# Moving the hi/lo key and query stacking to interleaved channel layouts, with per-key-step DMAs for keys and block-diagonal DMAs for queries

A Trainium2 kernel in raw Bass, reviewed for correctness before it was run.

## The reference

~~~python
import numpy as np
import jax
import jax.numpy as jnp
def _softmax(x, axis=-1):
    return jax.nn.softmax(x, axis=axis)
def _gelu(x):
    return jax.nn.gelu(x, approximate=True)
def _silu(x):
    return jax.nn.silu(x)
def _sigmoid(x):
    return jax.nn.sigmoid(x)
def _layernorm(x, axis=-1, eps=1e-05):
    m = jnp.mean(x, axis=axis, keepdims=True)
    v = jnp.var(x, axis=axis, keepdims=True)
    return (x - m) / jnp.sqrt(v + eps)
def _scatter_add(tgt, idx, src, axis=0):
    return tgt.at[idx].add(src)
def _segment_sum(src, seg, n):
    return jax.ops.segment_sum(src, seg, n)
kernel_name = 'mk_xattn_ffn_d1_seqx_r8_c1285b'
def setup_inputs(seed: int=0):
    np.random.seed(seed)
    _w = jnp.asarray
    def _rec_inputs():
        import jax
        import jax.numpy as jnp
        _rk = jax.random.key(seed)
        x = -0.0002928 + 1 * jax.random.normal(jax.random.fold_in(_rk, 1), (32, 100, 128), jnp.float32)
        _lenS = 100 - jax.random.randint(jax.random.fold_in(_rk, 7), (32,), 0, max(1, 100 // 4) + 1, jnp.int32)
        _lenS2 = 1444 - jax.random.randint(jax.random.fold_in(_rk, 8), (32,), 0, max(1, 1444 // 4) + 1, jnp.int32)
        _ctx_1024P = jax.random.normal(jax.random.fold_in(_rk, 11), (32, 16, 128), jnp.float32)
        _ctx_1024c = jax.random.dirichlet(jax.random.fold_in(_rk, 511), 0.3 * jnp.ones((16,), jnp.float32), (32, 1444))
        _ctx_1024t = jnp.einsum('bsk,bkd->bsd', _ctx_1024c, _ctx_1024P)
        _ctx_1024t = _ctx_1024t * jax.lax.rsqrt(jnp.mean(jnp.square(_ctx_1024t)) + 1e-12) * 0.953939
        ctx_1024 = -1.39393e-06 + 0.999914 * (_ctx_1024t + 0.3 * jax.random.normal(jax.random.fold_in(_rk, 611), (32, 1444, 128), jnp.float32))
        _validS = jnp.arange(100)[None, :] < _lenS[:, None]
        _validS2 = jnp.arange(1444)[None, :] < _lenS2[:, None]
        _causal = jnp.tril(jnp.ones((100, 100), dtype=bool))
        mask_BxS_bf1 = jnp.ones((32, 100), dtype=bool)
        return (x, ctx_1024, mask_BxS_bf1)
    x, ctx_1024, mask_BxS_bf1 = _rec_inputs()
    def _L0_xattn_setup():
        import jax, jax.numpy as jnp
        import numpy as np
        NUM_HEADS = 16
        TOKEN_DIM = 128
        D_HEAD = TOKEN_DIM // NUM_HEADS
        def masked_softmax(scores, mask):
            scores = jnp.clip(scores, -50.0, 50.0)
            exp_scores = jnp.exp(scores)
            if mask is not None:
                exp_scores = jnp.where(mask, exp_scores, 0.0)
            denom = jnp.sum(exp_scores, axis=-1, keepdims=True)
            denom = jnp.where(denom <= 0.0, 1.0, denom)
            return exp_scores / denom
        key = jax.random.key(seed)
        ks = jax.random.split(key, 8)
        B, Sq, Sk = (2, 256, 256)
        scale = 1.0 / np.sqrt(TOKEN_DIM)
        return {'Q': jax.random.normal(ks[0], (B, Sq, TOKEN_DIM), dtype=jnp.float32), 'K': jax.random.normal(ks[1], (B, Sk, TOKEN_DIM), dtype=jnp.float32), 'V': jax.random.normal(ks[2], (B, Sk, TOKEN_DIM), dtype=jnp.float32), 'mask': jnp.ones((B, Sq), dtype=bool), 'W_q': jax.random.normal(ks[3], (TOKEN_DIM, TOKEN_DIM), dtype=jnp.float32) * scale, 'W_k': jax.random.normal(ks[4], (TOKEN_DIM, TOKEN_DIM), dtype=jnp.float32) * scale, 'W_v': jax.random.normal(ks[5], (TOKEN_DIM, TOKEN_DIM), dtype=jnp.float32) * scale, 'W_o': jax.random.normal(ks[6], (TOKEN_DIM, TOKEN_DIM), dtype=jnp.float32) * scale}
    _L0_xattn_all = _L0_xattn_setup()
    _L0_xattn_in = {k: v for k, v in _L0_xattn_all.items() if k in ('W_q', 'W_k', 'W_v', 'W_o')}
    del _L0_xattn_all
    def _L0_ffn_setup():
        import jax, jax.numpy as jnp
        import numpy as np
        TOP_K = 2
        key = jax.random.key(seed)
        k1, k2, k3, k4 = jax.random.split(key, 4)
        B, N, D, E, F = (4, 256, 128, 8, 512)
        x = jax.random.normal(k1, (B, N, D), dtype=jnp.float32)
        gate_w = jax.random.normal(k2, (D, E), dtype=jnp.float32) * D ** (-0.5)
        w1 = jax.random.normal(k3, (E, D, F), dtype=jnp.float32) * D ** (-0.5)
        w2 = jax.random.normal(k4, (E, F, D), dtype=jnp.float32) * F ** (-0.5)
        return {'x': x, 'gate_w': gate_w, 'w1': w1, 'w2': w2}
    _L0_ffn_all = _L0_ffn_setup()
    _L0_ffn_in = {k: v for k, v in _L0_ffn_all.items() if k in ('gate_w', 'w1', 'w2')}
    del _L0_ffn_all
    return {'x': x, 'ctx_1024': ctx_1024, 'mask_BxS_bf1': mask_BxS_bf1, 'L0_xattn_W_q': _L0_xattn_in['W_q'], 'L0_xattn_W_k': _L0_xattn_in['W_k'], 'L0_xattn_W_v': _L0_xattn_in['W_v'], 'L0_xattn_W_o': _L0_xattn_in['W_o'], 'L0_ffn_gate_w': _L0_ffn_in['gate_w'], 'L0_ffn_w1': _L0_ffn_in['w1'], 'L0_ffn_w2': _L0_ffn_in['w2']}
def reference(x, ctx_1024, mask_BxS_bf1, L0_xattn_W_q, L0_xattn_W_k, L0_xattn_W_v, L0_xattn_W_o, L0_ffn_gate_w, L0_ffn_w1, L0_ffn_w2):
    import jax
    import jax.numpy as jnp
    def _L0_xattn_ref(Q, K, V, mask, W_q, W_k, W_v, W_o):
        import jax, jax.numpy as jnp
        import numpy as np
        NUM_HEADS = 16
        TOKEN_DIM = 128
        D_HEAD = TOKEN_DIM // NUM_HEADS
        def masked_softmax(scores, mask):
            scores = jnp.clip(scores, -50.0, 50.0)
            exp_scores = jnp.exp(scores)
            if mask is not None:
                exp_scores = jnp.where(mask, exp_scores, 0.0)
            denom = jnp.sum(exp_scores, axis=-1, keepdims=True)
            denom = jnp.where(denom <= 0.0, 1.0, denom)
            return exp_scores / denom
        B = Q.shape[0]
        q = (Q @ W_q.T).reshape(B, -1, NUM_HEADS, D_HEAD).transpose(0, 2, 1, 3)
        k = (K @ W_k.T).reshape(B, -1, NUM_HEADS, D_HEAD).transpose(0, 2, 1, 3)
        v = (V @ W_v.T).reshape(B, -1, NUM_HEADS, D_HEAD).transpose(0, 2, 1, 3)
        scores = jnp.einsum('bhqd,bhkd->bhqk', q, k) / np.sqrt(D_HEAD)
        m = mask[:, None, :, None] if mask is not None else None
        attn = masked_softmax(scores, m)
        out = jnp.einsum('bhqk,bhkd->bhqd', attn, v)
        out = out.transpose(0, 2, 1, 3).reshape(B, -1, NUM_HEADS * D_HEAD)
        return out @ W_o.T
    def _L0_ffn_ref(x, gate_w, w1, w2):
        import jax, jax.numpy as jnp
        import numpy as np
        TOP_K = 2
        E = gate_w.shape[-1]
        gate_logits = jnp.einsum('bnd,de->bne', x, gate_w)
        gate_probs = jax.nn.softmax(gate_logits, axis=-1)
        top_k_probs, top_k_idx = jax.lax.top_k(gate_probs, TOP_K)
        top_k_weights = top_k_probs / jnp.sum(top_k_probs, axis=-1, keepdims=True)
        comb = jnp.sum(jax.nn.one_hot(top_k_idx, E, dtype=x.dtype) * top_k_weights[..., None], axis=2)
        h = jax.nn.gelu(jnp.einsum('bnd,edf->benf', x, w1))
        expert_out = jnp.einsum('benf,efd->bend', h, w2)
        output = jnp.einsum('bne,bend->bnd', comb, expert_out)
        return output
    x = x + _L0_xattn_ref(_layernorm(x, axis=-1), ctx_1024, ctx_1024, mask_BxS_bf1, L0_xattn_W_q, L0_xattn_W_k, L0_xattn_W_v, L0_xattn_W_o)
    x = x + _L0_ffn_ref(_layernorm(x, axis=-1), L0_ffn_gate_w, L0_ffn_w1, L0_ffn_w2)
    return x
_drawn_inputs = setup_inputs
def setup_inputs(seed=0):
    import zlib
    import numpy as np
    out = dict(_drawn_inputs(seed))
    spreads = {}
    factors = {}
    for name, (base, spread) in spreads.items():
        noise = np.random.default_rng([zlib.crc32(name.encode()), seed]).standard_normal(out[name].shape)
        drawn = base * np.exp(spread * noise) if base else spread * noise
        out[name] = jnp.asarray(drawn.astype(out[name].dtype))
    for name, factor in factors.items():
        out[name] = (out[name] * factor).astype(out[name].dtype)
    return out
~~~

## The kernel before

This version passed the check below.

Parts that the change does not touch are left out, as marked.

~~~python
from contextlib import ExitStack
import math
import numpy as np
import concourse.bass as bass
from concourse import mybir
F32 = mybir.dt.float32
F32R = mybir.dt.float32r
U8 = mybir.dt.uint8
U32 = mybir.dt.uint32
I32 = mybir.dt.int32
ALU = mybir.AluOpType
ACT = mybir.ActivationFunctionType
AX = mybir.AxisListType
P = 128
HEADS = 16
EPS = 1e-5
CLIP = 50.0
TOP = 2
def xattn_moe(nc, x, ctx, mask, W_q, W_k, W_v, W_o, gate_w, w1, w2, out):
    B, SQ, D = x.shape
    SK = ctx.shape[1]
    E, _, F = w1.shape
    DH = D // HEADS
    TILES = -(-SK // P)
    FULL = SK // P
    TAIL = SK - FULL * P
    GROUPS = 4
    HG = HEADS // GROUPS
    GQ = HG * SQ
    PAIRS = HEADS // 2
    VW = 2 * DH + 1
    PQ = 2 * SQ
    CB = 3
    CHUNKS = TILES * GROUPS // CB
    RING = 8
    LAST_CHUNK = [(t * GROUPS + GROUPS - 1) // CB for t in range(TILES)]
    HALVES = 2 * TILES
    LAG = 2
    HALF_AT = [4 * (h // 6) + LAG + (2, 2, 2, 4, 4, 4)[h % 6] for h in range(HALVES)]
    KC = 4
    KSTEPS = TILES // KC
    KEY_COLS = [slice(k * KC * P, min((k + 1) * KC * P, SK)) for k in range(KSTEPS)]
    KEYS = [cols.stop - cols.start for cols in KEY_COLS]
    SCALE = 1.0 / math.sqrt(DH)
    LOW, HIGH = float(np.exp(np.float32(-CLIP))), float(np.exp(np.float32(CLIP)))
    KD = 16 * 4 * GROUPS
    QB = 4
    NQ = QB * SQ
    QSTEPS = B // QB
    DVE_NORMS = 4
    FC = F // P
    CAP = B * SQ
    ROW = D + 2
    TOKEN, HOME, WEIGHT = 0, D, D + 1
    NB = 8
    YCHUNKS = 8
    YB = B // YCHUNKS
    YPOOL = YB // 4
    NOWHERE = 1 << 20
    NT = (TOP * B * SQ + E * (P - 1)) // P
    assert (NT - 1) % NB == 0 and CAP % P == 0
    assert CHUNKS == 16 and TILES == 12 and B % 2 == 0 and D == P
    PREPARE = [("query", 0)]
# ... lines 64 to 66 left out
    FINISH = [("heads", 0), ("queries", 0), ("project", 0), ("tokens", 0), ("gate", 0), ("rank", 0)]
    STEPS = (PREPARE[1:7] + FINISH[:3] + PREPARE[:1] + PREPARE[7:8] + FINISH[3:5] + PREPARE[8:] + FINISH[5:])
    IN_LAST = [s in FINISH for s in STEPS]
    ALONE = PREPARE[7:9] + PREPARE[:1] + PREPARE[9:]
    FIRST_STEPS = [s if s in PREPARE else ("norm", QSTEPS - len(FINISH) + FINISH.index(s)) for s in STEPS]
    assert len(STEPS) == CHUNKS and QSTEPS - len(FINISH) == 2
    PROJECTED, GATED = STEPS.index(("project", 0)), STEPS.index(("gate", 0))
    def scratch_step(b, c):
        if isinstance(b, int) and b == B - 1:
            c = sum(IN_LAST[:c])
        return len(STEPS) * b + len(ALONE) + c
    def planned(b, c):
        if isinstance(b, int) and b == 0:
            return FIRST_STEPS[c]
# ... lines 81 to 83 left out
    def last_tile(c):
        return (c * CB + CB - 1) // GROUPS
    def later(b, least=1):
        return not isinstance(b, int) or b >= least
    def carry_wait(engine, told):
        engine.sem_inc(told, 1)
    es = ExitStack()
    with es:
        def sb(name, shape, dt=F32):
            return es.enter_context(nc.sbuf_tensor(name, shape, dt))
        def ps(name, shape):
            return es.enter_context(nc.psum_tensor(name, shape, F32))
        def sem(name):
            return es.enter_context(nc.semaphore(name))
# ... lines 98 to 100 left out
        rstd = sb("rstd", [SQ, B])
        half = sb("half", [SQ, B])
        mask_u8 = sb("mask_u8", [B, SQ], U8)
        mask_rows = sb("mask_rows", [B, SQ])
        mask_f = sb("mask_f", [SQ, B])
        w_turned = sb("w_turned", [P, 4, P])
        wq_rep = sb("wq_rep", [P, GROUPS, 4, HG * DH])
        q_parts = sb("q_parts", [P, GROUPS, SQ], F32R)
        own_head = sb("own_head", [P, 4, HG])
        head_mask = sb("head_mask", [P, HG])
        q_stack = [sb(f"q_stack{p}", [P, GROUPS, HG, SQ], F32R) for p in range(2)]
        xT_and_ctx = sb("xT_and_ctx", [P, B * SQ + TILES * D])
        xT = xT_and_ctx[:, 0:B * SQ]
        ctx_nat = [xT_and_ctx[:, B * SQ:].rearrange("p (t d) -> p t d", d=D),
                   sb("ctx_nat1", [P, TILES, D])[:]]
        w1_sb = xT_and_ctx[:, 0:E * F].rearrange("p (e f) -> p e f", e=E)
        ctxT = sb("ctxT", [P, TILES * P])
# ... lines 118 to 187 left out
        expert_rows = nc.dram_tensor("expert_rows", [E * CAP + P, ROW], F32, kind="Internal").ap()
        outputs = nc.dram_tensor("expert_outputs", [TOP * B * SQ, D], F32, kind="Internal").ap()
# ... lines 190 to 209 left out
        normed_ready = sem("normed_ready")
        w_in_psum = sem("w_in_psum")
        w_turned_ready = sem("w_turned_ready")
        xT_in_psum = sem("xT_in_psum")
        xT_ready = sem("xT_ready")
        wq_rep_ready = sem("wq_rep_ready")
        own_head_step = sem("own_head_step")
        head_mask_ready = sem("head_mask_ready")
        q_hi_ready = sem("q_hi_ready")
        q_stacked = sem("q_stacked")
        ctx_loaded = [sem(f"ctx_loaded{p}") for p in range(2)]
        scratch_filled = sem("scratch_filled")
        scratch_emptied = sem("scratch_emptied")
        k_hi_ready = sem("k_hi_ready")
        k_split = sem("k_split")
        q_split = sem("q_split")
        k_stacked = sem("k_stacked")
        scores_ready = sem("scores_ready")
        exp_ready = sem("exp_ready")
        probs_ready = sem("probs_ready")
        pv_done = sem("pv_done")
        o_taken = sem("o_taken")
        rden_ready = sem("rden_ready")
# ... lines 233 to 284 left out
        WQ, WK, WV, WO = range(4)
# ... lines 286 to 296 left out
        def _(sp):
# ... lines 298 to 307 left out
            for h in range(2):
                part = slice(0, QB) if h == 0 else slice(QB, B)
                sp.dma_start(x_all[:, part, :], x[part].rearrange("b q d -> q b d")).then_inc(x_loaded[h], 16)
            load_ctx(1, 1)
            sp.dma_start(gate_sb[:], gate_w).then_inc(gate_loaded, 16)
            def fill_rows(b):
                if later(b):
                    sp.wait_ge(rows_filled, 16 * b)
                sp.dma_start(expert_rows[0:E * CAP, :].rearrange("(e r) c -> r e c", e=E)[bass.ds(b * SQ, SQ)],
                             fill[0:SQ, :].unsqueeze(1).broadcast_to([SQ, E, ROW])).then_inc(rows_filled, 16)
            def stack_keys(p):
                R = HG * DH
                for t, part in enumerate((k_hi, k_lo, k_hi, k_lo)):
                    for g in range(GROUPS):
                        sp.dma_start(k_stack[p][t * R:(t + 1) * R, g, :].bitcast(F32),
                                     part[g * R:(g + 1) * R, :].bitcast(F32)).then_inc(k_stacked, 16)
            sp.wait_ge(cleared, 3)
            sp.wait_ge(k_split, KSTEPS)
            stack_keys(0)
            sp.wait_ge(fill_step, 2)
            sp.dma_start(expert_rows[E * CAP:E * CAP + P, :], fill[:]).then_inc(spare_rows_filled, 16)
            fill_rows(0)
            def during(b, p):
                if later(b):
                    sp.wait_ge(scores_ready, CHUNKS * b)
                    carry_wait(sp, sp_passed)
                if not (isinstance(b, int) and b + 2 >= B):
                    sp.wait_ge(scratch_filled, scratch_step(b, 0))
                    load_ctx(b + 2, p)
                fill_rows(b + 1)
                sp.wait_ge(k_split, KSTEPS * (b + 2))
                stack_keys(1 - p)
            during(0, 0)
            during(1, 1)
            with sp.Fori(1, B // 2 - 1) as i:
                during(2 * i, 0)
                during(2 * i + 1, 1)
            during(B - 2, 0)
            sp.wait_ge(scratch_filled, scratch_step(B - 2, STEPS.index(("query", 0))) + 1)
            sp.dma_start(w1_sb, w1.rearrange("e d f -> d e f")).then_inc(w_experts_loaded, 16)
            for e in range(E):
# ... lines 349 to 379 left out
        def _(pool):
            for padded in (ctxT[:], k_hi[:].bitcast(F32), k_lo[:].bitcast(F32)):
                nc.gpsimd.memset(padded[:, SK:TILES * P], 0.0).then_inc(cleared, 1)
            nc.gpsimd.memset(half[:], -0.5).then_inc(half_ready, 1)
            for p in range(2):
                nc.gpsimd.memset(v_ones[p][:, 0:FULL, :, 2 * DH], 1.0).then_inc(cleared, 1)
                nc.gpsimd.memset(v_ones[p][:, FULL, :, 2 * DH], 0.0).then_inc(cleared, 1)
            pool.wait_ge(cleared, 7)
            for p in range(2):
                nc.gpsimd.memset(v_ones[p][0:TAIL, FULL, :, 2 * DH], 1.0).then_inc(cleared, 1)
            nc.gpsimd.memset(ident[:], 0.0).then_inc(ident_ready, 1)
            pool.wait_ge(ident_ready, 1)
            nc.gpsimd.affine_select(out=ident[:], in_=ident[:], compare_op=ALU.not_equal, fill=1.0,
                                    base=0, pattern=[[-1, P]], channel_multiplier=1).then_inc(ident_ready, 1)
            nc.gpsimd.memset(own_head[:], 1.0).then_inc(own_head_step, 1)
            pool.wait_ge(own_head_step, 1)
            nc.gpsimd.affine_select(out=own_head[:], in_=own_head[:], compare_op=ALU.is_ge, fill=0.0, base=0,
                                    pattern=[[-HG * DH, 4], [-DH, HG]], channel_multiplier=1
                                    ).then_inc(own_head_step, 1)
            pool.wait_ge(own_head_step, 2)
            nc.gpsimd.affine_select(out=own_head[:], in_=own_head[:], compare_op=ALU.is_ge, fill=0.0, base=DH - 1,
                                    pattern=[[HG * DH, 4], [DH, HG]], channel_multiplier=-1
                                    ).then_inc(own_head_step, 1)
            pool.wait_ge(half_ready, 1)
            def invert_deviations(r):
                part = slice(r * QB, (r + 1) * QB)
                pool.wait_ge(moments_ready, r + 1)
                nc.gpsimd.tensor_scalar(rstd[:, part], moments[:, part, 1], EPS, None, ALU.add).then_inc(var_ready, 1)
                pool.wait_ge(var_ready, r + 1)
                nc.gpsimd.tensor_tensor(rstd[:, part], rstd[:, part], half[:, part], ALU.pow).then_inc(rstd_ready, 1)
            for r in range(2):
                invert_deviations(r)
            nc.gpsimd.memset(fill[:], 0.0).then_inc(fill_step, 1)
            pool.wait_ge(fill_step, 1)
            nc.gpsimd.memset(fill[:, HOME:HOME + 1], float(NOWHERE)).then_inc(fill_step, 1)
            nc.gpsimd.memset(before[:], 1.0).then_inc(before_step, 1)
            pool.wait_ge(before_step, 1)
            nc.gpsimd.affine_select(out=before[:], in_=before[:], compare_op=ALU.is_ge, fill=0.0, base=-1,
                                    pattern=[[1, SQ]], channel_multiplier=-1).then_inc(before_step, 1)
            nc.gpsimd.memset(ones[:], 1.0).then_inc(rows_ones_ready, 1)
            nc.gpsimd.iota(expert_ids_i[:], pattern=[[1, E]], base=0, channel_multiplier=0).then_inc(ids_step, 1)
            nc.gpsimd.iota(base_i[:], pattern=[[CAP, E]], base=0, channel_multiplier=0).then_inc(ids_step, 1)
            nc.gpsimd.iota(home_i[:], pattern=[[B * SQ, TOP]], base=0, channel_multiplier=1).then_inc(ids_step, 1)
            nc.gpsimd.iota(tile_i[:], pattern=[[1, NT]], base=0, channel_multiplier=0).then_inc(ids_step, 1)
            for r in range(2, DVE_NORMS):
                invert_deviations(r)
            for r in range(DVE_NORMS, QSTEPS):
                invert_deviations(r)
                pool.wait_ge(rstd_ready, r + 1)
                for j in range(QB):
                    b = r * QB + j
                    nc.gpsimd.tensor_scalar(normed[r][:, j, :], x_all[:, b, :], moments[:, b, 0:1],
                                            rstd[:, b:b + 1], ALU.subtract, ALU.mult).then_inc(normed_ready, 1)
            def invert_deviation(f):
                pool.wait_ge(homes_next, f + 1)
                if later(f):
                    pool.wait_ge(rows_sent, 16 * TOP * f)
                carry_wait(pool, pool_passed)
                nc.gpsimd.tensor_copy(rows[:, :, HOME], home[:]).then_inc(homes_written, 1)
                pool.wait_ge(homes_written, f + 1)
                carry_wait(pool, pool_passed)
                nc.gpsimd.tensor_scalar(home[:], home[:], float(SQ), None, ALU.add).then_inc(homes_next, 1)
                pool.wait_ge(moments1_ready, f + 1)
                carry_wait(pool, pool_passed)
                nc.gpsimd.tensor_scalar(rstd1[:, 0:1], moments1[:, 1:2], EPS, None, ALU.add).then_inc(var1_ready, 1)
                pool.wait_ge(var1_ready, f + 1)
                nc.gpsimd.tensor_tensor(rstd1[:, 1:2], rstd1[:, 0:1], half[:, 0:1], ALU.pow).then_inc(rstd1_ready, 1)
            def route(f):
                pool.wait_ge(routes_ready, f + 1)
                pool.wait_ge(rows_filled, 16 * (f + 1))
                carry_wait(pool, pool_passed)
                for k in range(TOP):
                    nc.gpsimd.indirect_dma_start(
                        out=expert_rows[0:E * CAP, :], out_offset=bass.IndirectOffsetOnAxis(ap=row_atu[:, k:k + 1], axis=0),
                        in_=rows[:, k, :], in_offset=None).then_inc(rows_sent, 16)
            def during(b, p):
                if later(b):
# ... lines 457 to 468 left out
            def send(t, n):
                pool.wait_ge(y_ready, t + 1)
                carry_wait(pool, pool_passed)
                nc.gpsimd.indirect_dma_start(
                    out=outputs[:, :], out_offset=bass.IndirectOffsetOnAxis(ap=tile_home[n][:], axis=0),
# ... lines 474 to 481 left out
        def _(pe):
# ... lines 483 to 489 left out
                return nc.tensor.matmul(into[:, 0:KEYS[k]], w_turned[:, WK, :], ctxT[:, KEY_COLS[k]],
                                        start=True, stop=True)
            def project_q(b):
                cols = slice(b * SQ, (b + 1) * SQ) if isinstance(b, int) else bass.ds(b * SQ, SQ)
                for g in range(GROUPS):
                    last = nc.tensor.matmul(scratch[:, g * SQ:(g + 1) * SQ],
                                            wq_rep[:, g, :, :].rearrange("p t r -> p (t r)"),
                                            xT[:, cols], start=True, stop=True)
                return last
            def project_v(k):
                for j in range(KC):
                    t = k * KC + j
                    last = nc.tensor.matmul(scratch[:, j * P:(j + 1) * P], ctxT[:, t * P:(t + 1) * P],
# ... lines 503 to 547 left out
                last.then_inc(scratch_filled, 1)
            def score_chunk(p, c):
                for m in range(CB):
                    t, g = divmod(c * CB + m, GROUPS)
                    last = nc.tensor.matmul(scores[:, c % 2, m, 0:GQ],
                                            k_stack[p][:, g, t * P:(t + 1) * P],
                                            q_stack[p][:, g, :, :].rearrange("p h q -> p (h q)"),
                                            start=True, stop=True)
                last.then_inc(scores_ready, 1)
            def weigh_values(p, h):
                t, s = divmod(h, 2)
                for g in range(GROUPS):
                    c, m = divmod(t * GROUPS + g, CB)
# ... lines 561 to 573 left out
            for k in range(KSTEPS):
                turn_ctx(scores[:, 0, k, :], 0, k).then_inc(ctx_turned, 1)
            pe.wait_ge(w_turned_ready, 1)
            for k in range(KSTEPS):
                pe.wait_ge(ctxT_ready, k + 1)
                project_k(scores[:, 1, k, :], k).then_inc(keys_projected, 1)
            pe.wait_ge(mask_cast, 1)
            nc.tensor.transpose(scores[0:SQ, 0, 2, 0:B], mask_rows[:], ident[0:B, 0:B]).then_inc(mask_in_psum, 1)
            for step, (name, k) in enumerate(ALONE):
                if name == "query":
                    for r in range(2):
                        turn_tokens(scores[:, 0, r, :], r).then_inc(xT_in_psum, 1)
                    pe.wait_ge(xT_ready, 1)
                    pe.wait_ge(wq_rep_ready, 1)
                into_scratch(name, k, 0, 0, None, step)
            pe.wait_ge(xT_ready, 2)
            pe.wait_ge(k_split, KSTEPS)
            pe.wait_ge(mask_ready, 1)
            pe.wait_ge(q_stacked, 1)
            pe.wait_ge(k_stacked, KD)
            score_chunk(0, 0)
            def attend(i, p, b, last_one):
                for c in range(CHUNKS):
                    if c + 1 < CHUNKS:
                        if later(b) or c >= 1:
                            pe.wait_ge(exp_ready, CHUNKS * b + c)
                        score_chunk(p, c + 1)
                    elif not last_one:
                        pe.wait_ge(q_stacked, b + 2)
                        pe.wait_ge(k_stacked, KD * (b + 2))
                        pe.wait_ge(exp_ready, CHUNKS * b + c)
                        score_chunk(1 - p, 0)
                    name, k = planned(b, c)
                    if name == "turn" and k == 0:
                        pe.wait_ge(ctx_loaded[1 - p], 32 * (i + 1 + p))
                    if name:
                        into_scratch(name, k, 1 - p, b + 1, b - 1, scratch_step(b, c))
                    for h in range(HALVES):
                        if HALF_AT[h] == c:
                            pe.wait_ge(probs_ready, CHUNKS * b + LAST_CHUNK[h // 2] + 1)
                            if h == 0 and later(b):
                                pe.wait_ge(o_taken, b)
# ... lines 616 to 619 left out
                        elif HALF_AT[h] == c + CHUNKS and later(b):
                            pe.wait_ge(probs_ready, CHUNKS * (b - 1) + LAST_CHUNK[h // 2] + 1)
                            weigh_values(1 - p, h)
            attend(0, 0, 0, False)
# ... lines 624 to 629 left out
            for h in range(HALVES):
                if HALF_AT[h] >= CHUNKS:
                    pe.wait_ge(probs_ready, CHUNKS * (B - 1) + LAST_CHUNK[h // 2] + 1)
                    weigh_values(1, h)
            for n, (name, k) in enumerate(FINISH):
                into_scratch(name, k, None, None, B - 1, scratch_step(B - 1, CHUNKS) + n)
            pe.wait_ge(scratch_emptied, scratch_step(B - 1, CHUNKS) + len(FINISH))
            pe.wait_ge(table_ready, 2)
            pe.wait_ge(w_experts_loaded, 16 * (1 + E))
# ... lines 639 to 675 left out
                    tile(NB * i + n, n, i)
            tile(NT - 1, 0, NT // NB)
            down(NT - 1, 0)
        @block.scalar
        def _(act):
            act.wait_ge(w_in_psum, 1)
            nc.scalar.copy(w_turned[:].rearrange("p n d -> p (n d)"), scores[:, 1, 2, :]
                           ).then_inc(w_turned_ready, 1)
            for k in range(KSTEPS):
                act.wait_ge(ctx_turned, k + 1)
                nc.scalar.copy(ctxT[:, KEY_COLS[k]], scores[:, 0, k, 0:KEYS[k]]).then_inc(ctxT_ready, 1)
            act.wait_ge(w_turned_ready, 1)
            nc.scalar.copy(wq_rep[:], w_turned[:, WQ, :].rearrange("p (g r) -> p g r", g=GROUPS)
                           .unsqueeze(2).broadcast_to([P, GROUPS, 4, HG * DH])).then_inc(wq_rep_ready, 1)
            def take(name, k, b, f, step):
                if name not in ("norm", "turn", "key", "query", "queries", "tokens"):
                    return
                act.wait_ge(scratch_filled, step + 1)
                if name == "norm":
                    nc.scalar.copy(xT[:, k * NQ:(k + 1) * NQ], scratch[:, 0:NQ]).then_inc(scratch_emptied, 1)
                elif name == "turn":
                    nc.scalar.copy(ctxT[:, KEY_COLS[k]], scratch[:, 0:KEYS[k]]).then_inc(scratch_emptied, 1)
                elif name == "key":
                    if later(b):
                        act.wait_ge(k_split, KSTEPS * (b - 1) + k + 1)
                    nc.scalar.copy(k_full[:, k, 0:KEYS[k]], scratch[:, 0:KEYS[k]]).then_inc(scratch_emptied, 1)
                elif name == "query":
                    if later(b):
                        act.wait_ge(q_split, b)
                    nc.scalar.copy(q_full[:], scratch[:, 0:GROUPS * SQ]).then_inc(scratch_emptied, 1)
                elif name == "queries":
                    nc.scalar.copy(attnT[:], scratch[:, 0:SQ]).then_inc(scratch_emptied, 1)
                else:
                    nc.scalar.copy(zT[:], scratch[:, 0:SQ]).then_inc(scratch_emptied, 1)
            def second_share(f):
                act.wait_ge(gate_diff_ready, f + 1)
                nc.scalar.activation(gate_exp[:], gate_diff[:], ACT.Exp).then_inc(gate_exp_ready, 1)
            for step, (name, k) in enumerate(ALONE):
                if name == "query":
                    for r in range(2):
                        act.wait_ge(xT_in_psum, r + 1)
                        nc.scalar.copy(xT[:, r * NQ:(r + 1) * NQ], scores[:, 0, r, 0:NQ]).then_inc(xT_ready, 1)
                if name == "value":
                    act.wait_ge(scratch_filled, step + 1)
# ... lines 720 to 723 left out
            def attend(b):
                for c in range(CHUNKS):
                    act.wait_ge(scores_ready, CHUNKS * b + c + 1)
                    if later(b) or c >= RING:
                        act.wait_ge(pv_done, HALVES * b + 2 * last_tile(c - RING) + 2)
# ... lines 729 to 745 left out
            def take_tile(t, n):
                act.wait_ge(tile_turned, t + 1)
                if not isinstance(t, int) or t >= 2:
                    act.wait_ge(hidden_in_psum, t - 1)
                nc.scalar.copy(tileT[:, n % 2, :], scores[:, n % 2, 2, 0:P]).then_inc(tileT_ready, 1)
            def gelu(t, n):
                act.wait_ge(hidden_in_psum, t + 1)
# ... lines 753 to 768 left out
        def _(dve):
            nc.vector.memset(o_sum[:], 0.0).then_inc(o_cleared, 1)
            def split_keys(b, k, step):
                cols = KEY_COLS[k]
                dve.wait_ge(scratch_emptied, step + 1)
                if later(b):
                    dve.wait_ge(k_stacked, KD * b)
                nc.vector.tensor_copy(k_hi[:, cols], k_full[:, k, 0:KEYS[k]]).then_inc(k_hi_ready, 1)
                dve.wait_ge(k_hi_ready, KSTEPS * b + k + 1)
                nc.vector.tensor_tensor(k_lo[:, cols], k_full[:, k, 0:KEYS[k]], k_hi[:, cols].bitcast(F32),
                                        ALU.subtract).then_inc(k_split, 1)
            def split_queries(p, b, step):
                dve.wait_ge(scratch_emptied, step + 1)
                if later(b):
                    dve.wait_ge(q_stacked, b)
                flat = q_parts[:].rearrange("p g q -> p (g q)")
                nc.vector.tensor_copy(flat, q_full[:]).then_inc(q_hi_ready, 1)
                dve.wait_ge(q_hi_ready, b + 1)
                nc.vector.tensor_tensor(flat[P // 2:P, :], q_full[P // 2:P, :],
                                        flat[P // 2:P, :].bitcast(F32), ALU.subtract
                                        ).then_inc(q_split, 1)
                dve.wait_ge(q_split, b + 1)
                if later(b, 2):
                    dve.wait_ge(scores_ready, CHUNKS * (b - 1))
                for h in range(HG):
                    ins = nc.vector.tensor_scalar(q_stack[p][:, :, h, :], q_parts[:].bitcast(F32), head_mask[:, h:h + 1],
                                                  None, ALU.mult)
                ins.then_inc(q_stacked, 1)
            def split(name, k, p, b, step):
                if name == "key":
                    split_keys(b, k, step)
                if name == "query":
                    split_queries(p, b, step)
            def take_values(p, k, step):
                dve.wait_ge(scratch_filled, step + 1)
                nc.vector.tensor_copy(v_ones[p][:, k * KC:(k + 1) * KC, :, 0:2 * DH],
                                      scratch[:].rearrange("p (t n d) -> p t n d", t=KC, n=PAIRS)
                                      ).then_inc(scratch_emptied, 1)
            def first_keys(k):
                cols = KEY_COLS[k]
                dve.wait_ge(keys_projected, k + 1)
                nc.vector.tensor_copy(k_hi[:, cols], scores[:, 1, k, 0:KEYS[k]]).then_inc(k_hi_ready, 1)
                dve.wait_ge(k_hi_ready, k + 1)
                nc.vector.tensor_tensor(k_lo[:, cols], scores[:, 1, k, 0:KEYS[k]], k_hi[:, cols].bitcast(F32),
                                        ALU.subtract).then_inc(k_split, 1)
            def moments_of(r):
                if r < 2:
                    dve.wait_ge(x_loaded[r], 16)
                for b in range(r * QB, (r + 1) * QB):
                    ins = nc.vector.bn_stats(stats[:, b, :], x_all[:, b, :])
                ins.then_inc(stats_ready, 1)
                dve.wait_ge(stats_ready, r + 1)
                for b in range(r * QB, (r + 1) * QB):
                    ins = nc.vector.bn_aggr(moments[:, b, :], stats[:, b, :])
                ins.then_inc(moments_ready, 1)
            def first_norm(r):
                dve.wait_ge(rstd_ready, r + 1)
                for j in range(QB):
                    b = r * QB + j
                    nc.vector.tensor_scalar(normed[r][:, j, :], x_all[:, b, :], moments[:, b, 0:1],
                                            rstd[:, b:b + 1], ALU.subtract, ALU.mult).then_inc(normed_ready, 1)
            dve.wait_ge(mask_loaded, 16)
            nc.vector.tensor_copy(mask_rows[:], mask_u8[:]).then_inc(mask_cast, 1)
            dve.wait_ge(own_head_step, 3)
            nc.vector.tensor_reduce(head_mask[:], own_head[:].rearrange("p t h -> p h t"), AX.X, ALU.add
                                    ).then_inc(head_mask_ready, 1)
            moments_of(0)
            moments_of(1)
            for k in range(KSTEPS):
                first_keys(k)
            for r in range(2):
                first_norm(r)
            for r in range(2, QSTEPS):
                moments_of(r)
                if r == 3:
                    split_queries(0, 0, ALONE.index(("query", 0)))
            for r in range(2, DVE_NORMS):
                first_norm(r)
            dve.wait_ge(mask_in_psum, 1)
            nc.vector.tensor_copy(mask_f[:], scores[0:SQ, 0, 2, 0:B]).then_inc(mask_ready, 1)
            dve.wait_ge(ids_step, 4)
            nc.vector.tensor_copy(expert_ids[:], expert_ids_i[:]).then_inc(ids_step, 1)
            nc.vector.tensor_copy(base[:], base_i[:]).then_inc(ids_step, 1)
            nc.vector.tensor_copy(first_row[:], base_i[0:1, :]).then_inc(ids_step, 1)
            nc.vector.tensor_copy(home[:], home_i[:]).then_inc(homes_next, 1)
            nc.vector.tensor_copy(tile_no[:], tile_i[:]).then_inc(ids_step, 1)
            dve.wait_ge(ids_step, 8)
            def clip(b, c):
                dve.wait_ge(exp_ready, CHUNKS * b + c + 1)
                chunk = probs[:, c % RING, :, :].rearrange("p m q -> p (m q)")
                nc.vector.tensor_scalar(chunk, chunk, LOW, HIGH, ALU.max, ALU.min).then_inc(probs_ready, 1)
# ... lines 860 to 862 left out
            def heads(f, step):
                dve.wait_ge(scratch_filled, step + 1)
                sums = scratch[0:SQ, :].rearrange("q (s h g w) -> q s h g w", s=2, h=2, g=GROUPS)
                nc.vector.reciprocal(rden[:].rearrange("q (s h) g -> q s h g", s=2),
                                     sums[:, :, :, :, 2 * DH]).then_inc(rden_ready, 1)
                dve.wait_ge(rden_ready, f + 1)
                for h in range(2):
                    dst = attn[:].rearrange("q (g s h d) -> q s h g d", g=GROUPS, s=2, h=2)[:, :, h, :, :]
                    r = rden[:].rearrange("q (s h) g -> q s h g", s=2)[:, :, h, :]
                    ins = nc.vector.tensor_tensor(
                        dst, sums[:, :, h, :, h * DH:(h + 1) * DH],
                        r.unsqueeze(3).broadcast_to([SQ, 2, GROUPS, DH]), ALU.mult)
                ins.then_inc(scratch_emptied, 1)
            def tokens_of(f):
                return x_all[:, bass.ds(f, 1), :].rearrange("q o d -> q (o d)")
            def project(f, step):
# ... lines 879 to 881 left out
                nc.vector.scalar_tensor_tensor(out=tokens_of(f), in0=scratch[0:SQ, 0:D],
                                               scalar=mask_f[:, bass.ds(f, 1)], in1=tokens_of(f),
                                               op0=ALU.mult, op1=ALU.add).then_inc(scratch_emptied, 1)
                dve.wait_ge(scratch_emptied, step + 1)
                carry_wait(dve, dve_passed)
# ... lines 887 to 909 left out
            def pick(f):
# ... lines 911 to 916 left out
                dve.wait_ge(picks_ready, f + 1)
                nc.vector.tensor_tensor(chosen[:], picks[:, 0, :], picks[:, 1, :], ALU.add).then_inc(chosen_ready, 1)
            def rank(f, step):
                dve.wait_ge(gate_exp_ready, f + 1)
                nc.vector.tensor_scalar(gate_sum[:], gate_exp[:], 1.0, None, ALU.add).then_inc(gate_sum_ready, 1)
                dve.wait_ge(scratch_filled, step + 1)
                nc.vector.tensor_tensor(place[:], scratch[0:SQ, 0:E], base[:], ALU.add).then_inc(place_ready, 1)
                dve.wait_ge(gate_sum_ready, f + 1)
                nc.vector.reciprocal(rows[:, 0, WEIGHT:WEIGHT + 1], gate_sum[:]).then_inc(weight_ready, 1)
# ... lines 926 to 928 left out
                nc.vector.tensor_tensor(place_of[:], picks[:], place[:].unsqueeze(1).broadcast_to([SQ, TOP, E]),
                                        ALU.mult).then_inc(place_of_ready, 1)
                dve.wait_ge(weight_ready, f + 1)
                nc.vector.tensor_tensor(rows[:, 1, WEIGHT:WEIGHT + 1], rows[:, 0, WEIGHT:WEIGHT + 1], gate_exp[:],
                                        ALU.mult).then_inc(weights_ready, 1)
                dve.wait_ge(place_of_ready, f + 1)
                nc.vector.tensor_reduce(row_at[:], place_of[:], AX.X, ALU.add).then_inc(row_at_ready, 1)
                dve.wait_ge(row_at_ready, f + 1)
                nc.vector.tensor_copy(row_atu[:], row_at[:]).then_inc(routes_ready, 1)
# ... lines 938 to 946 left out
            def attend(p, b):
                for c in range(CHUNKS):
# ... lines 949 to 954 left out
                    name, k = planned(b, c)
                    if later(b) and c == PROJECTED + 2:
                        norm_tokens(b - 1)
                    if name == "value":
                        take_values(1 - p, k, scratch_step(b, c))
                    if c:
                        split(*planned(b, c - 1), 1 - p, b + 1, scratch_step(b, c - 1))
                    finish(name, b - 1, scratch_step(b, c))
                    if later(b) and c == GATED + 1:
                        pick(b - 1)
            attend(0, 0)
            attend(1, 1)
            with dve.Fori(1, B // 2 - 1) as i:
# ... lines 968 to 979 left out
            step = 0
            def chain(ins):
                nonlocal step
                step += 1
                ins.then_inc(table_step, 1)
                dve.wait_ge(table_step, step)
            dve.wait_ge(scratch_emptied, scratch_step(B - 1, CHUNKS) + len(FINISH))
            chain(nc.vector.scalar_tensor_tensor(out=tiles_i[:], in0=base[0:1, :], scalar=float(P - 1),
                                                 in1=first_row[:], op0=ALU.add, op1=ALU.subtract))
# ... lines 989 to 1008 left out
            chain(nc.vector.tensor_reduce(tile_passed, passed, AX.X, ALU.add))
            nc.vector.tensor_scalar(table[:, 0, :], tile_passed, float(E - 1), None, ALU.min).then_inc(table_ready, 1)
            dve.wait_ge(table_ready, 2)
            dve.wait_ge(w_experts_loaded, 16 * (1 + E))
# ... lines 1013 to 1042 left out
_INS = ['x', 'ctx_1024', 'mask_BxS_bf1', 'L0_xattn_W_q', 'L0_xattn_W_k', 'L0_xattn_W_v', 'L0_xattn_W_o',
        'L0_ffn_gate_w', 'L0_ffn_w1', 'L0_ffn_w2']
_OUTS = [((32, 100, 128), 'float32')]
def kernel(**inputs):
# ... lines 1047 to 1052 left out
    for name in _INS:
# ... lines 1054 to 1057 left out
        args.append(nc.dram_tensor(f"in_{name}_dram", a.shape, _mybir.dt.from_np(a.dtype), kind="ExternalInput").ap())
    for i, (shape, dtype) in enumerate(_OUTS):
        dt = _mybir.dt.from_np(_np.dtype(dtype))
        args.append(nc.dram_tensor(f"out_{i}_dram", shape, dt, kind="ExternalOutput").ap())
# ... lines 1062 to 1066 left out
~~~

## The change

The change interleaves the four hi/lo parts along the partitions, so that the stationary stack holds channel r of part t at partition 4r+t. W_k's columns are permuted to match, so one DMA per part and key step fills all four groups. A third of the keys can then be stacked, and waited for, on its own.
The queries no longer need four masked VectorE products. `q_stack` is cleared once, and each head's 32 rows go onto its block diagonal by DMA. A single `scalar_tensor_tensor` with a per-partition 0/-1 scalar makes the hi and lo rows in place.

~~~diff
--- before.py
+++ after.py
@@ -42,9 +42,10 @@
     KEY_COLS = [slice(k * KC * P, min((k + 1) * KC * P, SK)) for k in range(KSTEPS)]
     KEYS = [cols.stop - cols.start for cols in KEY_COLS]
     SCALE = 1.0 / math.sqrt(DH)
     LOW, HIGH = float(np.exp(np.float32(-CLIP))), float(np.exp(np.float32(CLIP)))
-    KD = 16 * 4 * GROUPS
+    KD = 16 * 4
+    QD = 16 * HG
     QB = 4
     NQ = QB * SQ
     QSTEPS = B // QB
     DVE_NORMS = 4
@@ -103,13 +104,13 @@
         mask_u8 = sb("mask_u8", [B, SQ], U8)
         mask_rows = sb("mask_rows", [B, SQ])
         mask_f = sb("mask_f", [SQ, B])
         w_turned = sb("w_turned", [P, 4, P])
-        wq_rep = sb("wq_rep", [P, GROUPS, 4, HG * DH])
+        wq_rep = sb("wq_rep", [P, GROUPS, HG * DH, 4])
         q_parts = sb("q_parts", [P, GROUPS, SQ], F32R)
-        own_head = sb("own_head", [P, 4, HG])
-        head_mask = sb("head_mask", [P, HG])
-        q_stack = [sb(f"q_stack{p}", [P, GROUPS, HG, SQ], F32R) for p in range(2)]
+        own_low = sb("own_low", [P, HG * DH])
+        minus_low = sb("minus_low", [P, 1])
+        q_stack = [sb(f"q_stack{p}", [P, HG, GROUPS, SQ], F32R) for p in range(2)]
         xT_and_ctx = sb("xT_and_ctx", [P, B * SQ + TILES * D])
         xT = xT_and_ctx[:, 0:B * SQ]
         ctx_nat = [xT_and_ctx[:, B * SQ:].rearrange("p (t d) -> p t d", d=D),
                    sb("ctx_nat1", [P, TILES, D])[:]]
@@ -212,19 +213,20 @@
         w_turned_ready = sem("w_turned_ready")
         xT_in_psum = sem("xT_in_psum")
         xT_ready = sem("xT_ready")
         wq_rep_ready = sem("wq_rep_ready")
-        own_head_step = sem("own_head_step")
-        head_mask_ready = sem("head_mask_ready")
+        own_low_step = sem("own_low_step")
+        minus_low_ready = sem("minus_low_ready")
+        q_stack_cleared = sem("q_stack_cleared")
         q_hi_ready = sem("q_hi_ready")
         q_stacked = sem("q_stacked")
         ctx_loaded = [sem(f"ctx_loaded{p}") for p in range(2)]
         scratch_filled = sem("scratch_filled")
         scratch_emptied = sem("scratch_emptied")
         k_hi_ready = sem("k_hi_ready")
         k_split = sem("k_split")
         q_split = sem("q_split")
-        k_stacked = sem("k_stacked")
+        k_stacked = [sem(f"k_stacked{k}") for k in range(KSTEPS)]
         scores_ready = sem("scores_ready")
         exp_ready = sem("exp_ready")
         probs_ready = sem("probs_ready")
         pv_done = sem("pv_done")
@@ -314,17 +316,25 @@
                 if later(b):
                     sp.wait_ge(rows_filled, 16 * b)
                 sp.dma_start(expert_rows[0:E * CAP, :].rearrange("(e r) c -> r e c", e=E)[bass.ds(b * SQ, SQ)],
                              fill[0:SQ, :].unsqueeze(1).broadcast_to([SQ, E, ROW])).then_inc(rows_filled, 16)
-            def stack_keys(p):
-                R = HG * DH
-                for t, part in enumerate((k_hi, k_lo, k_hi, k_lo)):
-                    for g in range(GROUPS):
-                        sp.dma_start(k_stack[p][t * R:(t + 1) * R, g, :].bitcast(F32),
-                                     part[g * R:(g + 1) * R, :].bitcast(F32)).then_inc(k_stacked, 16)
+            def stack_keys(p, b):
+                for k in range(KSTEPS):
+                    sp.wait_ge(k_split, KSTEPS * b + k + 1)
+                    cols = slice(k * KC * P, (k + 1) * KC * P)
+                    for t, part in enumerate((k_hi, k_lo, k_hi, k_lo)):
+                        sp.dma_start(k_stack[p][t:P:4, :, cols].bitcast(F32),
+                                     part[:, cols].bitcast(F32)).then_inc(k_stacked[k], 16)
+            def stack_queries(p):
+                R = 4 * DH
+                for h in range(HG):
+                    sp.dma_start(q_stack[p][h * R:(h + 1) * R, h, :, :].bitcast(F32),
+                                 q_parts[h * R:(h + 1) * R, :, :].bitcast(F32)).then_inc(q_stacked, 16)
             sp.wait_ge(cleared, 3)
-            sp.wait_ge(k_split, KSTEPS)
-            stack_keys(0)
+            stack_keys(0, 0)
+            sp.wait_ge(q_stack_cleared, 2)
+            sp.wait_ge(q_split, 1)
+            stack_queries(0)
             sp.wait_ge(fill_step, 2)
             sp.dma_start(expert_rows[E * CAP:E * CAP + P, :], fill[:]).then_inc(spare_rows_filled, 16)
             fill_rows(0)
             def during(b, p):
@@ -334,10 +344,11 @@
                 if not (isinstance(b, int) and b + 2 >= B):
                     sp.wait_ge(scratch_filled, scratch_step(b, 0))
                     load_ctx(b + 2, p)
                 fill_rows(b + 1)
-                sp.wait_ge(k_split, KSTEPS * (b + 2))
-                stack_keys(1 - p)
+                stack_keys(1 - p, b + 1)
+                sp.wait_ge(q_split, b + 2)
+                stack_queries(1 - p)
             during(0, 0)
             during(1, 1)
             with sp.Fori(1, B // 2 - 1) as i:
                 during(2 * i, 0)
@@ -390,17 +401,17 @@
             nc.gpsimd.memset(ident[:], 0.0).then_inc(ident_ready, 1)
             pool.wait_ge(ident_ready, 1)
             nc.gpsimd.affine_select(out=ident[:], in_=ident[:], compare_op=ALU.not_equal, fill=1.0,
                                     base=0, pattern=[[-1, P]], channel_multiplier=1).then_inc(ident_ready, 1)
-            nc.gpsimd.memset(own_head[:], 1.0).then_inc(own_head_step, 1)
-            pool.wait_ge(own_head_step, 1)
-            nc.gpsimd.affine_select(out=own_head[:], in_=own_head[:], compare_op=ALU.is_ge, fill=0.0, base=0,
-                                    pattern=[[-HG * DH, 4], [-DH, HG]], channel_multiplier=1
-                                    ).then_inc(own_head_step, 1)
-            pool.wait_ge(own_head_step, 2)
-            nc.gpsimd.affine_select(out=own_head[:], in_=own_head[:], compare_op=ALU.is_ge, fill=0.0, base=DH - 1,
-                                    pattern=[[HG * DH, 4], [DH, HG]], channel_multiplier=-1
-                                    ).then_inc(own_head_step, 1)
+            nc.gpsimd.memset(own_low[:], -1.0).then_inc(own_low_step, 1)
+            pool.wait_ge(own_low_step, 1)
+            nc.gpsimd.affine_select(out=own_low[:], in_=own_low[:], compare_op=ALU.is_ge, fill=0.0, base=-2,
+                                    pattern=[[-4, HG * DH]], channel_multiplier=1).then_inc(own_low_step, 1)
+            pool.wait_ge(own_low_step, 2)
+            nc.gpsimd.affine_select(out=own_low[:], in_=own_low[:], compare_op=ALU.is_ge, fill=0.0, base=3,
+                                    pattern=[[4, HG * DH]], channel_multiplier=-1).then_inc(own_low_step, 1)
+            for p in range(2):
+                nc.gpsimd.memset(q_stack[p][:].bitcast(F32), 0.0).then_inc(q_stack_cleared, 1)
             pool.wait_ge(half_ready, 1)
             def invert_deviations(r):
                 part = slice(r * QB, (r + 1) * QB)
                 pool.wait_ge(moments_ready, r + 1)
@@ -492,9 +503,9 @@
             def project_q(b):
                 cols = slice(b * SQ, (b + 1) * SQ) if isinstance(b, int) else bass.ds(b * SQ, SQ)
                 for g in range(GROUPS):
                     last = nc.tensor.matmul(scratch[:, g * SQ:(g + 1) * SQ],
-                                            wq_rep[:, g, :, :].rearrange("p t r -> p (t r)"),
+                                            wq_rep[:, g, :, :].rearrange("p r t -> p (r t)"),
                                             xT[:, cols], start=True, stop=True)
                 return last
             def project_v(k):
                 for j in range(KC):
@@ -550,9 +561,9 @@
                 for m in range(CB):
                     t, g = divmod(c * CB + m, GROUPS)
                     last = nc.tensor.matmul(scores[:, c % 2, m, 0:GQ],
                                             k_stack[p][:, g, t * P:(t + 1) * P],
-                                            q_stack[p][:, g, :, :].rearrange("p h q -> p (h q)"),
+                                            q_stack[p][:, :, g, :],
                                             start=True, stop=True)
                 last.then_inc(scores_ready, 1)
             def weigh_values(p, h):
                 t, s = divmod(h, 2)
@@ -588,20 +599,23 @@
                 into_scratch(name, k, 0, 0, None, step)
             pe.wait_ge(xT_ready, 2)
             pe.wait_ge(k_split, KSTEPS)
             pe.wait_ge(mask_ready, 1)
-            pe.wait_ge(q_stacked, 1)
-            pe.wait_ge(k_stacked, KD)
+            pe.wait_ge(q_stacked, QD)
+            pe.wait_ge(k_stacked[0], KD)
             score_chunk(0, 0)
             def attend(i, p, b, last_one):
                 for c in range(CHUNKS):
                     if c + 1 < CHUNKS:
                         if later(b) or c >= 1:
                             pe.wait_ge(exp_ready, CHUNKS * b + c)
+                        for k in range(1, KSTEPS):
+                            if c + 1 == k * KC * GROUPS // CB:
+                                pe.wait_ge(k_stacked[k], KD * (b + 1))
                         score_chunk(p, c + 1)
                     elif not last_one:
-                        pe.wait_ge(q_stacked, b + 2)
-                        pe.wait_ge(k_stacked, KD * (b + 2))
+                        pe.wait_ge(q_stacked, QD * (b + 2))
+                        pe.wait_ge(k_stacked[0], KD * (b + 2))
                         pe.wait_ge(exp_ready, CHUNKS * b + c)
                         score_chunk(1 - p, 0)
                     name, k = planned(b, c)
                     if name == "turn" and k == 0:
@@ -678,16 +692,19 @@
             down(NT - 1, 0)
         @block.scalar
         def _(act):
             act.wait_ge(w_in_psum, 1)
-            nc.scalar.copy(w_turned[:].rearrange("p n d -> p (n d)"), scores[:, 1, 2, :]
+            nc.scalar.copy(w_turned[:, WK, :].rearrange("p (h d g) -> p h d g", h=HG, d=DH),
+                           scores[:, 1, 2, WK * P:(WK + 1) * P].rearrange("p (g h d) -> p h d g", g=GROUPS, h=HG))
+            nc.scalar.copy(w_turned[:, WQ, :], scores[:, 1, 2, WQ * P:(WQ + 1) * P])
+            nc.scalar.copy(w_turned[:, WV:, :].rearrange("p n d -> p (n d)"), scores[:, 1, 2, WV * P:]
                            ).then_inc(w_turned_ready, 1)
             for k in range(KSTEPS):
                 act.wait_ge(ctx_turned, k + 1)
                 nc.scalar.copy(ctxT[:, KEY_COLS[k]], scores[:, 0, k, 0:KEYS[k]]).then_inc(ctxT_ready, 1)
             act.wait_ge(w_turned_ready, 1)
             nc.scalar.copy(wq_rep[:], w_turned[:, WQ, :].rearrange("p (g r) -> p g r", g=GROUPS)
-                           .unsqueeze(2).broadcast_to([P, GROUPS, 4, HG * DH])).then_inc(wq_rep_ready, 1)
+                           .unsqueeze(3).broadcast_to([P, GROUPS, HG * DH, 4])).then_inc(wq_rep_ready, 1)
             def take(name, k, b, f, step):
                 if name not in ("norm", "turn", "key", "query", "queries", "tokens"):
                     return
                 act.wait_ge(scratch_filled, step + 1)
@@ -771,35 +788,27 @@
             def split_keys(b, k, step):
                 cols = KEY_COLS[k]
                 dve.wait_ge(scratch_emptied, step + 1)
                 if later(b):
-                    dve.wait_ge(k_stacked, KD * b)
+                    dve.wait_ge(k_stacked[k], KD * b)
                 nc.vector.tensor_copy(k_hi[:, cols], k_full[:, k, 0:KEYS[k]]).then_inc(k_hi_ready, 1)
                 dve.wait_ge(k_hi_ready, KSTEPS * b + k + 1)
                 nc.vector.tensor_tensor(k_lo[:, cols], k_full[:, k, 0:KEYS[k]], k_hi[:, cols].bitcast(F32),
                                         ALU.subtract).then_inc(k_split, 1)
-            def split_queries(p, b, step):
+            def split_queries(b, step):
                 dve.wait_ge(scratch_emptied, step + 1)
                 if later(b):
-                    dve.wait_ge(q_stacked, b)
+                    dve.wait_ge(q_stacked, QD * b)
                 flat = q_parts[:].rearrange("p g q -> p (g q)")
                 nc.vector.tensor_copy(flat, q_full[:]).then_inc(q_hi_ready, 1)
                 dve.wait_ge(q_hi_ready, b + 1)
-                nc.vector.tensor_tensor(flat[P // 2:P, :], q_full[P // 2:P, :],
-                                        flat[P // 2:P, :].bitcast(F32), ALU.subtract
-                                        ).then_inc(q_split, 1)
-                dve.wait_ge(q_split, b + 1)
-                if later(b, 2):
-                    dve.wait_ge(scores_ready, CHUNKS * (b - 1))
-                for h in range(HG):
-                    ins = nc.vector.tensor_scalar(q_stack[p][:, :, h, :], q_parts[:].bitcast(F32), head_mask[:, h:h + 1],
-                                                  None, ALU.mult)
-                ins.then_inc(q_stacked, 1)
-            def split(name, k, p, b, step):
+                nc.vector.scalar_tensor_tensor(out=flat, in0=flat.bitcast(F32), scalar=minus_low[:], in1=q_full[:],
+                                               op0=ALU.mult, op1=ALU.add).then_inc(q_split, 1)
+            def split(name, k, b, step):
                 if name == "key":
                     split_keys(b, k, step)
                 if name == "query":
-                    split_queries(p, b, step)
+                    split_queries(b, step)
             def take_values(p, k, step):
                 dve.wait_ge(scratch_filled, step + 1)
                 nc.vector.tensor_copy(v_ones[p][:, k * KC:(k + 1) * KC, :, 0:2 * DH],
                                       scratch[:].rearrange("p (t n d) -> p t n d", t=KC, n=PAIRS)
@@ -828,11 +837,12 @@
                     nc.vector.tensor_scalar(normed[r][:, j, :], x_all[:, b, :], moments[:, b, 0:1],
                                             rstd[:, b:b + 1], ALU.subtract, ALU.mult).then_inc(normed_ready, 1)
             dve.wait_ge(mask_loaded, 16)
             nc.vector.tensor_copy(mask_rows[:], mask_u8[:]).then_inc(mask_cast, 1)
-            dve.wait_ge(own_head_step, 3)
-            nc.vector.tensor_reduce(head_mask[:], own_head[:].rearrange("p t h -> p h t"), AX.X, ALU.add
-                                    ).then_inc(head_mask_ready, 1)
+            dve.wait_ge(own_low_step, 3)
+            nc.vector.tensor_reduce(minus_low[:], own_low[:].unsqueeze(1), AX.X, ALU.add
+                                    ).then_inc(minus_low_ready, 1)
+            dve.wait_ge(minus_low_ready, 1)
             moments_of(0)
             moments_of(1)
             for k in range(KSTEPS):
                 first_keys(k)
@@ -840,9 +850,9 @@
                 first_norm(r)
             for r in range(2, QSTEPS):
                 moments_of(r)
                 if r == 3:
-                    split_queries(0, 0, ALONE.index(("query", 0)))
+                    split_queries(0, ALONE.index(("query", 0)))
             for r in range(2, DVE_NORMS):
                 first_norm(r)
             dve.wait_ge(mask_in_psum, 1)
             nc.vector.tensor_copy(mask_f[:], scores[0:SQ, 0, 2, 0:B]).then_inc(mask_ready, 1)
@@ -957,9 +967,9 @@
                         norm_tokens(b - 1)
                     if name == "value":
                         take_values(1 - p, k, scratch_step(b, c))
                     if c:
-                        split(*planned(b, c - 1), 1 - p, b + 1, scratch_step(b, c - 1))
+                        split(*planned(b, c - 1), b + 1, scratch_step(b, c - 1))
                     finish(name, b - 1, scratch_step(b, c))
                     if later(b) and c == GATED + 1:
                         pick(b - 1)
             attend(0, 0)
~~~

## The check

The check is the build for the chip, then a run in the instruction-level simulator with its race detector on. The run must end, and the outputs must be finite and agree with the reference within bounds. The ways it can end:

A. it passes
B. a data race: two accesses to the same memory (SBUF, PSUM or DRAM) that nothing orders, a PSUM bank conflict among them
C. a semaphore race: a wait that different increments can meet, or an increment or clear that is not ordered with a wait and can change what the wait sees
D. deadlock or hang: instructions wait on each other for ever, whether the build finds the cycle, the simulator stops, or the run times out
E. NaN or inf turns up in an output or on the way
F. wrong values: finite, but they differ from the reference by more than the check allows
G. a read of memory that was never written or still holds another tile's data, or an access out of bounds
H. the build refuses the kernel: no space, an operand or instruction that the hardware rules do not allow, or a check of the builder such as low-precision accumulation
I. the chip stops the program with an error

## The review, before the run

**Layout.** This is the riskiest part for silent errors.
- The WK copy puts W_k column `g*32+h*8+d` at `h*32+d*4+g`, so `k_hi` partition is `4r+g` with r = 8h+d.
- The DMA target `k_stack[p][t:P:4, :, cols]` walks r, g, column. Its source `part[:, cols]` walks partition 4r+g, column. Key channel (g, r) of part t therefore lands at partition 4r+t, group g.
- `wq_rep` is now `[P, GROUPS, 32, 4]` and flattened "(r t)", so `q_full` partition is 4r+t as well.
- Head h owns partitions 32h..32h+31, which is the slice in `stack_queries` with R = 32.
- Moving operand `q_stack[p][:, :, g, :]` runs (h, q), the old column order of `scores`. Values agree.

**Hi/lo split.** The two selects keep -1 where 2 <= p-4j <= 3, so `minus_low` is -1 for p%4 in {2,3} and 0 otherwise. Rows t=0,1 become 0*hi+q, rounded again to hi. Rows t=2,3 become q-hi. Keys are (hi, lo, hi, lo), so all four products appear once. `dve.wait_ge(minus_low_ready, 1)` orders the scalar.

**Counts.**
- `k_stacked[k]` gets 4 DMAs x 16 = 64 = KD per batch. `q_stacked` gets 4 x 16 = 64 = QD.
- Key step 1 begins at tile 4, product 16, chunk 16//3 = 5. Step 2 begins at product 32, chunk 10. The PE waits stand before exactly those chunks with `KD * (b + 1)`.
- Chunk 0 touches only tile 0, covered by `k_stacked[0]`.

**Semaphore order.** DMAs of batch b+1 may raise `k_stacked[1]` before PE reaches its wait for batch b. They cannot replace batch b's increments, because `split_keys` waits `k_stacked[k] >= KD * b` before the `k_split` that releases them. `rows_filled` already worked this way, with Pool waiting beside later SP fills that are serialised among themselves. `q_stacked` is serialised the same way by `split_queries`.

**Reuse.**
- `k_stack[1-p]` and `q_stack[1-p]` are overwritten in `during(b)` after `sp.wait_ge(scores_ready, CHUNKS * b)`, when every score of batch b-1 is done. The removed DVE wait is covered by this.
- `q_parts` is rewritten only after `q_stacked`, and `q_full` only after `q_split`, which is now on its last reader.
- `k_hi` columns are rewritten per step after their own semaphore.

**Uninitialised reads.** Pool clears both `q_stack` buffers. SP waits `q_stack_cleared` 2 before the first stacking, and PE inherits that through `q_stacked`. The last key DMA covers columns 1024..1535. The padding from 1444 was zeroed, and SP waited `cleared` 3.

**Progress.** In the prologue SP now also waits for `q_split` 1. That needs ACT, PE and normed tokens, whose visible loads were issued earlier on SP. The row fills come after it, and routing needs those much later. In the loop, query is step 9 and is split at chunk 10, before PE asks for it at chunk 15.

**ACT copies.** Three copies share one increment on the last. ScalarE is in-order, per the Trainium skill's "PSUM — Partial Sum Buffer". PE overwrites that bank only after `w_turned_ready`. DVE already uses the same single-increment idiom.

**Least trusted: operand rules.**
- The key DMA pairs `[32, 4, 512]` with `[128, 512]`. Both have 65,536 elements, the partition is in dim 0 on both sides, and no later dimension steps partitions. That is the form allowed by the skill's "DMA: Bandwidth & Descriptors". A strict shape check in the builder would refuse it.
- The score matmul pairs a `[128, 4, 100]` moving operand with a 400-column output.
- `q_stack` is cleared through an F32 view and read as F32R. `k_stack` was already filled through F32 views.
- The four key DMAs write interleaved partitions without mutual order. They are disjoint byte for byte, and only a detector using bounding ranges would object.
- SBUF grows by about 52 bytes per partition, and semaphores by three.

Chances: A 70%, B 7%, C 3%, D 2%, E 1%, F 3%, G 1%, H 12%, I 1%.

Forecast: A

## The result

The version passed the check. It also gave the right result on a Trainium2 chip.

## Why

The check passed and the chip gave the right result. The account below traces the printed lines. The slips named in it were not run.

**Channel layout.** Keys and queries must agree on what each partition means.
- The W_k copy reads columns as `"p (g h d) -> p h d g"` and writes them as `"p (h d g) -> p h d g"`. Key channel r = 8h+d of group g therefore comes out of the projection on partition 4r+g.
- `k_stack[p][t:P:4, :, cols]` takes those partitions in the order r, g and puts part t of channel r on partition 4r+t.
- `wq_rep`, flattened as `"p r t -> p (r t)"`, puts the query copies on the same 4r+t.
- Leaving `wq_rep` in its old (t, r) order while the keys moved would have multiplied unrelated channels and given finite wrong scores.

**Block diagonal.** `stack_queries` writes only rows 32h to 32h+31 of slot h. The other rows keep the zeros from `memset(q_stack[p][:].bitcast(F32), 0.0)` in every batch. `sp.wait_ge(q_stack_cleared, 2)` orders both clears before the first query-stacking DMA. A wait for 1 would have covered the first buffer's clear alone; the second's would then have rested on Pool's program order through `rstd_ready` and `q_split`.

**Hi and lo.** The two `affine_select` calls keep -1 where 2 <= p - 4j <= 3, so `minus_low` is -1 on parts 2 and 3 and 0 elsewhere. With key parts (hi, lo, hi, lo), each of the four products appears once. `dve.wait_ge(q_hi_ready, b + 1)` stands between the hi copy and the in-place step that reads it.

**Partial waits on keys.** Each step has 512 columns, or 4 tiles and 16 products of three per chunk. Step 1 is first needed by product 16, in chunk 5 (products 15 to 17). Step 2 is first needed by product 32, in chunk 10 (products 30 to 32). `c + 1 == k * KC * GROUPS // CB` gives exactly 5 and 10. Rounding up would have given 6 and 11, and chunks 5 and 10 would have read columns before the wait for their DMAs.

**Counts.** Four DMAs of 16 raise each `k_stacked[k]` by 64 per batch, which is `KD`. Four DMAs raise `q_stacked` by 64, which is `QD`. Increments of two batches cannot mix. `dve.wait_ge(k_stacked[k], KD * b)` precedes the split whose `k_split` releases batch b's DMAs, and `dve.wait_ge(q_stacked, QD * b)` does the same for queries.

**Reuse of the stacks.** VectorE used to wait on `scores_ready` before it overwrote `q_stack`. Now SP writes it, and in `during` SP first runs `sp.wait_ge(scores_ready, CHUNKS * b)`. At that count every score of batch b-1, the last user of buffer 1-p, is done. Batch 0 needs no such wait, since nothing has read buffer 1 yet.

**Progress.** SP newly waits for `q_split` in the prologue. The x loads stand before it in SP's code, and routing, which waits for the row fills that follow it, comes later. In the loop the query is step 9, VectorE splits it at chunk 10, and PE asks for it at chunk 15.

**Operands.** The build accepted the `[32, 4, 512]` against `[128, 512]` key DMA and the `[128, 4, 100]` moving operand.

**Not settled.** The runs do not show how much slack each order has. They also do not show whether the change is faster, since no timing is given.

## On a chip

A simulator pass alone leaves open whether silicon makes a same-engine write visible to the next instruction; the Trainium skill's "VectorE: DVE Perf Modes" reports stale reads there without a semaphore, and the code puts `dve.wait_ge(q_hi_ready, b + 1)` and `dve.wait_ge(minus_low_ready, 1)` at those places. It also leaves open whether the chip rounds F32R as the simulator does, which the hi/lo split depends on and on which nothing shown speaks. Here the chip run gave the right result.

## The review in hindsight

The forecast was right. The deciding step was tying the removed VectorE wait on `scores_ready` to one that remains on SP: "`k_stack[1-p]` and `q_stack[1-p]` are overwritten in `during(b)` after `sp.wait_ge(scores_ready, CHUNKS * b)`". With the chunk numbers 5 and 10 and the 64-per-batch counts, this answered the main race and semaphore questions. Carrying the partition index 4r+t through W_k, the key DMA, `wq_rep` and the score matmul did the same for wrong values.

The review rightly says `q_split` "is now on its last reader", though it was on the last instruction that read `q_full` before the change too. The review rests the three ScalarE copies on the engine being in-order, and the run accepted the single increment there.

The largest doubt, the operand shapes at 12% for H, was a fair one that the printed lines did not close; the build did.

## What to carry to other kernels

When a layout change permutes channels, follow one index from the weight columns through every copy and DMA to the contraction, on both operands. When a write moves from one engine to another, find the wait on the new writer that replaces the old one and compare the two counts. When one wait is split by column range, compute which trip first touches each range, rounding down where a trip straddles the boundary. Where a buffer is cleared once and partly rewritten later, check that the later writes never leave their own region.
